# Three-layer edge-conditioned graph convolution with LayerNorm, BatchNorm and residual

A Trainium2 kernel in raw Bass, and a series of changes to it. Each change is traced through the code, then its result is given.

The 400,000 sorted edges form 625 chunks of 128 × 5, processed in 125 rounds over five buffer slots for each of three layers. SP loads source indices and edge attributes into `src_s[j]` and `attr_s[j]`, Pool gathers node rows from `h_table` into `h_src[j]`, and DVE builds one-hot windows and attribute-row products. PE reduces a chunk into a 64-node window (`reduce_chunk`) and applies the edge weights (`apply_w`), ACT copies the reductions out of PSUM, and DVE adds each window into `nodes` at the chunk's base. Counting semaphores (`s_src`, `s_gath`, `s_form`, `s_g`, `s_gcopy`, `s_agg`, `s_add`) order the stages, each wait naming a chunk or round number. If the last destination of any chunk lies 64 or more above its first, `further_i` is above zero and all chunks go through extra passes of 512-wide windows; otherwise these passes are skipped.

## The reference

~~~python
import numpy as np
import jax
import jax.numpy as jnp
def _softmax(x, axis=-1):
    return jax.nn.softmax(x, axis=axis)
def _gelu(x):
    return jax.nn.gelu(x, approximate=True)
def _silu(x):
    return jax.nn.silu(x)
def _sigmoid(x):
    return jax.nn.sigmoid(x)
def _layernorm(x, axis=-1, eps=1e-05):
    m = jnp.mean(x, axis=axis, keepdims=True)
    v = jnp.var(x, axis=axis, keepdims=True)
    return (x - m) / jnp.sqrt(v + eps)
def _scatter_add(tgt, idx, src, axis=0):
    return tgt.at[idx].add(src)
def _segment_sum(src, seg, n):
    return jax.ops.segment_sum(src, seg, n)
kernel_name = 'mk_gnn_preln_d1_gnn_r8_bfa7a0'
def setup_inputs(seed: int=0):
    np.random.seed(seed)
    _w = jnp.asarray
    def _rec_inputs():
        import jax
        import jax.numpy as jnp
        _gk = jax.random.key(seed)
        x = 0.0001712 + 1 * jax.random.normal(jax.random.fold_in(_gk, 1), (12500, 16), jnp.float32)
        src = jax.random.randint(jax.random.fold_in(_gk, 2), (400000,), 0, 12500, jnp.int32)
        dst = jnp.minimum((12500 * jax.random.uniform(jax.random.fold_in(_gk, 3), (400000,)) ** 2.0).astype(jnp.int32), 99999)
        _o = jnp.argsort(dst, stable=True)
        src = src[_o]
        dst = dst[_o]
        edge_attr_8 = 0.000714719 + 1.00021 * jax.random.normal(jax.random.fold_in(_gk, 11), (400000, 8), jnp.float32)
        return (x, src, dst, edge_attr_8)
    x, src, dst, edge_attr_8 = _rec_inputs()
    def _L0_gnn_setup():
        import jax, jax.numpy as jnp
        import numpy as np
        N_NODES = 6250
        N_EDGES = 50000
        D = 16
        E_FEAT = 8
        N_LAYERS = 3
        BN_EPS = 1e-05
        def _nnconv(x, src, dst, edge_attr, ew, eb, rw, rb):
            W = (edge_attr @ ew + eb).reshape(edge_attr.shape[0], x.shape[1], rw.shape[1])
            xj = x[src]
            msg = jnp.einsum('ei,eio->eo', xj, W)
            agg = jax.ops.segment_sum(msg, dst, num_segments=x.shape[0])
            return agg + x @ rw + rb
        def _batchnorm(x, gamma, beta):
            mean = jnp.mean(x, axis=0)
            var = jnp.mean(jnp.square(x - mean), axis=0)
            return (x - mean) * jax.lax.rsqrt(var + BN_EPS) * gamma + beta
        key = jax.random.key(seed)
        ks = jax.random.split(key, 12)
        x = jax.random.normal(ks[0], (N_NODES, D), dtype=jnp.float32)
        edge_index = jax.random.randint(ks[1], (2, N_EDGES), 0, N_NODES, dtype=jnp.int64)
        edge_attr = jax.random.normal(ks[2], (N_EDGES, E_FEAT), dtype=jnp.float32)
        s = 0.1
        edge_w = jax.random.normal(ks[3], (N_LAYERS, E_FEAT, D * D), dtype=jnp.float32) * s
        edge_b = jax.random.normal(ks[4], (N_LAYERS, D * D), dtype=jnp.float32) * s
        root_w = jax.random.normal(ks[5], (N_LAYERS, D, D), dtype=jnp.float32) * s
        root_b = jax.random.normal(ks[6], (N_LAYERS, D), dtype=jnp.float32) * s
        bn_gamma = jnp.ones((N_LAYERS - 1, D), dtype=jnp.float32)
        bn_beta = jnp.zeros((N_LAYERS - 1, D), dtype=jnp.float32)
        pred_w = jax.random.normal(ks[7], (D, D), dtype=jnp.float32) * s
        pred_b = jax.random.normal(ks[8], (D,), dtype=jnp.float32) * s
        return {'x': x, 'edge_index': edge_index, 'edge_attr': edge_attr, 'edge_w': edge_w, 'edge_b': edge_b, 'root_w': root_w, 'root_b': root_b, 'bn_gamma': bn_gamma, 'bn_beta': bn_beta, 'pred_w': pred_w, 'pred_b': pred_b}
    _L0_gnn_all = _L0_gnn_setup()
    _L0_gnn_in = {k: v for k, v in _L0_gnn_all.items() if k in ('edge_w', 'edge_b', 'root_w', 'root_b', 'bn_gamma', 'bn_beta', 'pred_w', 'pred_b')}
    del _L0_gnn_all
    return {'x': x, 'src': src, 'dst': dst, 'edge_attr_8': edge_attr_8, 'L0_gnn_edge_w': _L0_gnn_in['edge_w'], 'L0_gnn_edge_b': _L0_gnn_in['edge_b'], 'L0_gnn_root_w': _L0_gnn_in['root_w'], 'L0_gnn_root_b': _L0_gnn_in['root_b'], 'L0_gnn_bn_gamma': _L0_gnn_in['bn_gamma'], 'L0_gnn_bn_beta': _L0_gnn_in['bn_beta'], 'L0_gnn_pred_w': _L0_gnn_in['pred_w'], 'L0_gnn_pred_b': _L0_gnn_in['pred_b']}
def reference(x, src, dst, edge_attr_8, L0_gnn_edge_w, L0_gnn_edge_b, L0_gnn_root_w, L0_gnn_root_b, L0_gnn_bn_gamma, L0_gnn_bn_beta, L0_gnn_pred_w, L0_gnn_pred_b):
    import jax
    import jax.numpy as jnp
    def _L0_gnn_ref(x, edge_index, edge_attr, edge_w, edge_b, root_w, root_b, bn_gamma, bn_beta, pred_w, pred_b):
        import jax, jax.numpy as jnp
        import numpy as np
        N_NODES = 6250
        N_EDGES = 50000
        D = 16
        E_FEAT = 8
        N_LAYERS = 3
        BN_EPS = 1e-05
        def _nnconv(x, src, dst, edge_attr, ew, eb, rw, rb):
            W = (edge_attr @ ew + eb).reshape(edge_attr.shape[0], x.shape[1], rw.shape[1])
            xj = x[src]
            msg = jnp.einsum('ei,eio->eo', xj, W)
            agg = jax.ops.segment_sum(msg, dst, num_segments=x.shape[0])
            return agg + x @ rw + rb
        def _batchnorm(x, gamma, beta):
            mean = jnp.mean(x, axis=0)
            var = jnp.mean(jnp.square(x - mean), axis=0)
            return (x - mean) * jax.lax.rsqrt(var + BN_EPS) * gamma + beta
        src, dst = (edge_index[0], edge_index[1])
        h = x
        for i in range(N_LAYERS - 1):
            h = _nnconv(h, src, dst, edge_attr, edge_w[i], edge_b[i], root_w[i], root_b[i])
            h = _batchnorm(h, bn_gamma[i], bn_beta[i])
            h = jax.nn.relu(h)
        h = _nnconv(h, src, dst, edge_attr, edge_w[-1], edge_b[-1], root_w[-1], root_b[-1])
        h = jax.nn.relu(h)
        return h @ pred_w + pred_b
    edge_index = jnp.stack([src, dst])
    h = jnp.maximum(_layernorm(x, axis=-1), 0.0)
    x = x + _L0_gnn_ref(h, edge_index, edge_attr_8, L0_gnn_edge_w, L0_gnn_edge_b, L0_gnn_root_w, L0_gnn_root_b, L0_gnn_bn_gamma, L0_gnn_bn_beta, L0_gnn_pred_w, L0_gnn_pred_b)
    return x
_drawn_inputs = setup_inputs
def setup_inputs(seed=0):
    import zlib
    import numpy as np
    out = dict(_drawn_inputs(seed))
    spreads = {'L0_gnn_bn_gamma': (1.0, 0.2), 'L0_gnn_bn_beta': (0.0, 0.1)}
    factors = {'L0_gnn_root_b': 8.0}
    for name, (base, spread) in spreads.items():
        noise = np.random.default_rng([zlib.crc32(name.encode()), seed]).standard_normal(out[name].shape)
        drawn = base * np.exp(spread * noise) if base else spread * noise
        out[name] = jnp.asarray(drawn.astype(out[name].dtype))
    for name, factor in factors.items():
        out[name] = (out[name] * factor).astype(out[name].dtype)
    return out
~~~

## The kernel

This version passes the check below.

~~~python
import concourse.bass as bass
from concourse import mybir
F32 = mybir.dt.float32
I32 = mybir.dt.int32
ALU = mybir.AluOpType
ACT = mybir.ActivationFunctionType
AX = mybir.AxisListType
DVE = mybir.EngineType.DVE
ENGINES = (mybir.EngineType.Pool, mybir.EngineType.Activation, mybir.EngineType.PE,
           mybir.EngineType.DVE, mybir.EngineType.SP)
P = 128
TILES = 5
SLOTS = 5
WINDOW = 64
WIDE = 512
LN_EPS = 1e-5
BN_EPS = 1e-5
def gnn(nc, x, src, dst, edge_attr, edge_w, edge_b, root_w, root_bt, gamma_t, beta_t, pred_w,
        pred_b, out):
    N, D = x.shape
    CHUNKS = src.shape[0]
    FEAT = edge_attr.shape[2] // TILES
    FD = FEAT * D
    LAYERS = edge_w.shape[0]
    ROWS = 125
    COLS = N // ROWS
    BLOCK = CHUNKS // SLOTS
    ROUNDS = CHUNKS // SLOTS
    NB = 500
    NBLOCKS = N // NB
    PER_T = NB // ROWS
    PER_R = COLS // 4
    FURTHER = -(-(N - WINDOW) // WIDE)
    assert ROWS * COLS == N and NBLOCKS * NB == N and BLOCK <= P and CHUNKS % SLOTS == 0
    assert FD == P and src.shape[1:] == (P, TILES)
    h_table = nc.dram_tensor("h_table", (N, D), F32, kind="Internal").ap()
    from contextlib import ExitStack
    ctx = ExitStack()
    with ctx:
        def sb(name, shape, dt=F32):
            return ctx.enter_context(nc.sbuf_tensor(name, shape, dt))
        def sem(name):
            return ctx.enter_context(nc.semaphore(name))
        w_feat = sb("w_feat", [FD, LAYERS, D])
        w_bias = sb("w_bias", [D, LAYERS, D])
        w_root = sb("w_root", [D, LAYERS, D])
        b_root = sb("b_root", [D, LAYERS])
        gamma = sb("gamma", [D, LAYERS - 1])
        beta = sb("beta", [D, LAYERS - 1])
        w_pred = sb("w_pred", [D, D])
        b_pred = sb("b_pred", [ROWS, D])
        ident = sb("ident", [P, P])
        ones = sb("ones", [P, P])
        iota_i = sb("iota_i", [P, WIDE], I32)
        iota = sb("iota", [P, WIDE])
        iota_w = sb("iota_w", [P, WIDE])
        x_rows = sb("x_rows", [ROWS, COLS, D])
        h_rows = sb("h_rows", [ROWS, COLS, D])
        nodes = sb("nodes", [D, N + WIDE])
        ln_a = sb("ln_a", [ROWS, COLS])
        ln_b = sb("ln_b", [ROWS, COLS])
        bn_parts = sb("bn_parts", [D, NBLOCKS, 6])
        bn_mv = sb("bn_mv", [D, 2])
        bn_s = sb("bn_s", [D, 4])
        ln_sq = sb("ln_sq", [ROWS, COLS, D])
        dst_i = sb("dst_i", [P, CHUNKS, TILES], I32)
        dst_rel = sb("dst_rel", [P, CHUNKS, TILES])
        chunk_ends = sb("chunk_ends", [P, 2, CHUNKS])
        ends_col = sb("ends_col", [BLOCK, 2, SLOTS])
        ends_diag = sb("ends_diag", [BLOCK, 2, SLOTS, BLOCK])
        ends_row = sb("ends_row", [P, 2, CHUNKS])
        base_i = sb("base_i", [1, CHUNKS], I32)
        span = sb("span", [1, CHUNKS])
        span_max = sb("span_max", [1, 1])
        further = sb("further", [1, FURTHER])
        further_n = sb("further_n", [1, 1])
        further_i = sb("further_i", [1, 1], I32)
        src_s = [sb(f"src_s{j}", [P, TILES], I32) for j in range(SLOTS)]
        attr_s = [sb(f"attr_s{j}", [P, TILES, FEAT]) for j in range(SLOTS)]
        h_src = [sb(f"h_src{j}", [P, TILES, D]) for j in range(SLOTS)]
        prod = [sb(f"prod{j}", [P, TILES, FEAT, D]) for j in range(SLOTS)]
        onehot = [sb(f"onehot{j}", [P, TILES, WINDOW]) for j in range(SLOTS)]
        g_feat = [sb(f"g_feat{j}", [FD, WINDOW]) for j in range(SLOTS)]
        g_bias = [sb(f"g_bias{j}", [D, WINDOW]) for j in range(SLOTS)]
        wide_hot = sb("wide_hot", [P, TILES, WIDE])
        wide_feat = sb("wide_feat", [FD, WIDE])
        wide_bias = sb("wide_bias", [D, WIDE])
        BANK = [0, 1, 2, 0, 1]
        ps_g = ctx.enter_context(nc.psum_tensor("ps_g", [P, 3, 512], F32))
        ps_a = ctx.enter_context(nc.psum_tensor("ps_a", [P, 3, 512], F32))
        ps_n = ctx.enter_context(nc.psum_tensor("ps_n", [P, 2, 512], F32))
        s_weights = sem("s_weights")
        s_x = sem("s_x")
        s_dst = sem("s_dst")
        s_const = sem("s_const")
        s_iota = sem("s_iota")
        s_ln = sem("s_ln")
        s_ln_std = sem("s_ln_std")
        s_prep = sem("s_prep")
        s_ends_t = sem("s_ends_t")
        s_ends_b = sem("s_ends_b")
        s_bases = sem("s_bases")
        s_table = sem("s_table")
        s_rows = sem("s_rows")
        s_turn = sem("s_turn")
        s_turned = sem("s_turned")
        s_src = [sem(f"s_src{j}") for j in range(SLOTS)]
        s_attr = [sem(f"s_attr{j}") for j in range(SLOTS)]
        s_gath = [sem(f"s_gath{j}") for j in range(SLOTS)]
        s_form = sem("s_form")
        s_g = sem("s_g")
        s_gcopy = sem("s_gcopy")
        s_agg = sem("s_agg")
        s_add = sem("s_add")
        s_bn = sem("s_bn")
        s_bn_std = sem("s_bn_std")
        s_bn_done = sem("s_bn_done")
        s_relu = sem("s_relu")
        s_out = sem("s_out")
        s_fin = sem("s_fin")
        w_src, w_attr, w_gath, w_rows = sem("w_src"), sem("w_attr"), sem("w_gath"), sem("w_rows")
        w_go_sp, w_form, w_g, w_copy, w_agg = (sem("w_go_sp"), sem("w_form"), sem("w_g"),
                                                sem("w_copy"), sem("w_agg"))
        w_go_pool, w_iota, w_prod, w_add = sem("w_go_pool"), sem("w_iota"), sem("w_prod"), sem("w_add")
        s_start = sem("s_start")
        s_whole = sem("s_whole")
        rows_of = lambda t: t.rearrange("(p j) d -> p j d", j=COLS)
        by_col = nodes[:, 0:N].rearrange("q (p j) -> q j p", j=COLS)
        by_row = nodes[:, 0:N].rearrange("q (p j) -> q p j", j=COLS)
        TURNS_IN = COLS // PER_T
        TURNS_OUT = COLS // PER_R
        def turns_before(layer):
            return TURNS_IN + layer * (NBLOCKS + TURNS_OUT)
        def further_windows(eng, engine_type, body):
            n = nc.values_load(further_i[0:1, 0:1], engines=(engine_type,), min_val=0,
                               max_val=FURTHER,
                               skip_runtime_bounds_check_because="a sum of FURTHER zeros or ones")
            with eng.If(n > 0):
                with eng.Fori(0, n) as w:
                    body.window(w)
                    with eng.Fori(0, CHUNKS) as c:
                        body.chunk(w, c)
            with eng.Else():
                eng.nop()
        class Body:
            def __init__(self, window, chunk):
                self.window, self.chunk = window, chunk
        def taken(eng, s, n):
            eng.wait_ge(s, n)
            eng.sem_clear(s)
        def ends_bank(m, k):
            n = m * SLOTS + k
            return (ps_g if n < 6 else ps_a)[:, n // 2 % 3, n % 2 * P:(n % 2 + 1) * P]
        block = ctx.enter_context(nc.Block())
        @block.sync
        def _(sp):
            sp.dma_start(x_rows[:], rows_of(x)).then_inc(s_x, 16)
            for j in range(SLOTS):
                sp.dma_start(src_s[j][:], src[j]).then_inc(s_src[j], 16)
                sp.dma_start(attr_s[j][:], edge_attr[j].rearrange("p (t f) -> p t f", t=TILES)) \
                  .then_inc(s_attr[j], 16)
            sp.dma_start(dst_i[:], dst).then_inc(s_dst, 16)
            for tile, view in (
                (w_feat[:], edge_w.rearrange("l f (i o) -> (f i) l o", o=D)),
                (w_bias[:], edge_b.rearrange("l (i o) -> i l o", o=D)),
                (w_root[:], root_w.rearrange("l i o -> i l o")),
                (b_root[:], root_bt), (gamma[:], gamma_t), (beta[:], beta_t),
                (w_pred[:], pred_w), (b_pred[:], pred_b.to_broadcast([ROWS, D])),
            ):
                sp.dma_start(tile, view).then_inc(s_weights, 16)
            for layer in range(LAYERS):
                done = layer * CHUNKS
                sp.wait_ge(s_rows, layer + 1 if layer == 0 else 1 + layer * TURNS_OUT)
                sp.dma_start(rows_of(h_table), h_rows[:]).then_inc(s_table, 16)
                def refill(c, j):
                    sp.wait_ge(s_g, c - SLOTS + 1 + done)
                    sp.dma_start(src_s[j][:], src[bass.ds(c, 1)].rearrange("a p t -> (a p) t")) \
                      .then_inc(s_src[j], 16)
                    sp.dma_start(attr_s[j][:], edge_attr[bass.ds(c, 1)].rearrange("a p (t f) -> (a p) t f", t=TILES)) \
                      .then_inc(s_attr[j], 16)
                with sp.Fori(1, ROUNDS) as r:
                    for j in range(SLOTS):
                        refill(r * SLOTS + j, j)
                def window(w):
                    pass
                def chunk(w, c):
                    taken(sp, w_go_sp, 1)
                    sp.dma_start(src_s[0][:], src[bass.ds(c, 1)].rearrange("a p t -> (a p) t")).then_inc(w_src, 16)
                    sp.dma_start(attr_s[0][:], edge_attr[bass.ds(c, 1)].rearrange("a p (t f) -> (a p) t f", t=TILES)).then_inc(w_attr, 16)
                sp.wait_ge(s_bases, 1)
                sp.wait_ge(s_form, (done + CHUNKS) * 2)
                further_windows(sp, mybir.EngineType.SP, Body(window, chunk))
                if layer < LAYERS - 1:
                    sp.wait_ge(s_whole, layer + 1)
                    for j in range(SLOTS):
                        sp.dma_start(src_s[j][:], src[j]).then_inc(s_src[j], 16)
                        sp.dma_start(attr_s[j][:], edge_attr[j].rearrange("p (t f) -> p t f", t=TILES)) \
                          .then_inc(s_attr[j], 16)
            sp.wait_ge(s_fin, 2 * TURNS_OUT)
            sp.dma_start(rows_of(out), h_rows[:]).then_inc(s_out, 16)
            sp.wait_ge(s_out, 16)
        @block.gpsimd
        def _(pool):
            pool.memset(ident[:], 0.0).then_inc(s_const, 1)
            pool.memset(ones[:], 1.0).then_inc(s_const, 1)
            pool.iota(iota_i[:], pattern=[[1, WIDE]], base=0, channel_multiplier=0).then_inc(s_const, 1)
            pool.wait_ge(s_const, 3)
            pool.affine_select(out=ident[:], in_=ident[:], compare_op=ALU.not_equal, fill=1.0,
                               base=0, pattern=[[-1, P]], channel_multiplier=1).then_inc(s_const, 1)
            def gather(j, signal):
                for t in range(TILES):
                    pool.indirect_dma_start(
                        out=h_src[j][:, t, :], out_offset=None, in_=h_table,
                        in_offset=bass.IndirectOffsetOnAxis(ap=src_s[j][:, t:t + 1], axis=0)
                    ).then_inc(signal, 16)
            for layer in range(LAYERS):
                done = layer * CHUNKS
                pool.wait_ge(s_table, 16 * (layer + 1))
                def step(r, j, first):
                    c = r * SLOTS + j
                    pool.wait_ge(s_src[j], (r + 1 + layer * ROUNDS) * 16)
                    pool.sem_inc(s_start, 1)
                    gather(j, s_gath[j])
                for j in range(SLOTS):
                    step(0, j, True)
                with pool.Fori(1, ROUNDS) as r:
                    for j in range(SLOTS):
                        step(r, j, False)
                def chunk(w, c):
                    taken(pool, w_go_pool, 1)
                    taken(pool, w_src, 16)
                    gather(0, w_gath)
                    pool.wait_ge(w_gath, 16 * TILES)
                    pool.dma_reset(range(w_gath.num, w_gath.num + 1))
                    pool.sem_clear(w_gath)
                    pool.sem_inc(w_rows, 1)
                pool.wait_ge(s_bases, 1)
                pool.wait_ge(s_g, done + CHUNKS)
                further_windows(pool, mybir.EngineType.Pool, Body(lambda w: None, chunk))
        @block.tensor
        def _(pe):
            mm = nc.tensor.matmul
            pe.wait_ge(s_const, 4)
            pe.wait_ge(s_rows, 1)
            for k in range(TURNS_IN):
                if k >= 2:
                    pe.wait_ge(s_turned, k - 1)
                for q in range(PER_T):
                    last = nc.tensor.transpose(ps_n[0:D, k % 2, q * ROWS:(q + 1) * ROWS],
                                               h_rows[:, k * PER_T + q, :], ident[0:ROWS, 0:ROWS])
                last.then_inc(s_turn, 1)
            pe.wait_ge(s_prep, 3)
            for k in range(SLOTS):
                for m in range(2):
                    last = nc.tensor.transpose(ends_bank(m, k)[0:BLOCK, :],
                                               chunk_ends[:, m, k * BLOCK:(k + 1) * BLOCK], ident[:])
            last.then_inc(s_ends_t, 1)
            pe.wait_ge(s_prep, 6)
            for k in range(SLOTS):
                for m in range(2):
                    last = mm(ends_bank(m, k)[:, 0:BLOCK], ones[0:BLOCK, :],
                              ends_diag[:, m, k, :], start=True, stop=True)
            last.then_inc(s_ends_b, 1)
            pe.wait_ge(s_weights, 8 * 16)
            def reduce_chunk(feat, bias, h, z, hot):
                for t in range(TILES):
                    mm(feat, z[:, t, :, :].rearrange("p f i -> p (f i)"), hot[:, t, :],
                       start=(t == 0), stop=(t == TILES - 1))
                for t in range(TILES):
                    last = mm(bias, h[:, t, :], hot[:, t, :], start=(t == 0), stop=(t == TILES - 1))
                return last
            def apply_w(layer, to, feat, bias):
                mm(to, w_feat[:, layer, :], feat, start=True, stop=False)
                return mm(to, w_bias[:, layer, :], bias, start=False, stop=True)
            for layer in range(LAYERS):
                done = layer * CHUNKS
                before = turns_before(layer)
                for b in range(NBLOCKS):
                    n = before + b
                    pe.wait_ge(s_turned, n if layer == 0 and b == 0 else n - 1)
                    mm(ps_n[0:D, n % 2, 0:NB], w_root[:, layer, :], nodes[:, b * NB:(b + 1) * NB],
                       start=True, stop=True).then_inc(s_turn, 1)
                if layer == 0:
                    pe.wait_ge(s_bases, 1)
                def reduce_step(r, j, first):
                    c = r * SLOTS + j
                    pe.wait_ge(s_form, (c + 1 + done) * 2)
                    if not (first and layer == 0 and j < 2):
                        pe.wait_ge(s_gcopy, (c - 1 + done) * 2)
                    reduce_chunk(ps_g[:, BANK[j], 0:WINDOW], ps_g[0:D, BANK[j], WINDOW:2 * WINDOW],
                                 h_src[j], prod[j], onehot[j]).then_inc(s_g, 1)
                def apply_step(r, j, first):
                    c = r * SLOTS + j
                    pe.wait_ge(s_gcopy, (c + 1 + done) * 2)
                    if not (first and layer == 0 and j < 2):
                        pe.wait_ge(s_add, c - 1 + done)
                    apply_w(layer, ps_a[0:D, BANK[j], 0:WINDOW], g_feat[j][:],
                            g_bias[j][:]).then_inc(s_agg, 1)
                for j in range(SLOTS):
                    reduce_step(0, j, True)
                    if j:
                        apply_step(0, j - 1, True)
                with pe.Fori(1, ROUNDS) as r:
                    for j in range(SLOTS):
                        reduce_step(r, j, False)
                        if j:
                            apply_step(r, j - 1, False)
                        else:
                            apply_step(r - 1, SLOTS - 1, False)
                apply_step(ROUNDS - 1, SLOTS - 1, False)
                def chunk(w, c):
                    taken(pe, w_form, 2)
                    reduce_chunk(ps_g[:, 0, :], ps_g[0:D, 1, :], h_src[0], prod[0], wide_hot).then_inc(w_g, 1)
                    taken(pe, w_copy, 2)
                    apply_w(layer, ps_a[0:D, 0, :], wide_feat[:], wide_bias[:]).then_inc(w_agg, 1)
                pe.wait_ge(s_gcopy, 2 * (done + CHUNKS))
                pe.wait_ge(s_add, done + CHUNKS)
                further_windows(pe, mybir.EngineType.PE, Body(lambda w: None, chunk))
                if layer < LAYERS - 1:
                    for k in range(TURNS_OUT):
                        n = before + NBLOCKS + k
                        pe.wait_ge(s_relu, layer * TURNS_OUT + k + 1)
                        pe.wait_ge(s_turned, n - 1)
                        for q in range(PER_R):
                            last = nc.tensor.transpose(ps_n[0:ROWS, n % 2, q * D:(q + 1) * D],
                                                       by_col[:, k * PER_R + q, :], ident[0:D, 0:D])
                        last.then_inc(s_turn, 1)
                else:
                    for k in range(TURNS_OUT):
                        n = before + NBLOCKS + k
                        pe.wait_ge(s_relu, layer * TURNS_OUT + k + 1)
                        if k >= 2:
                            pe.wait_ge(s_fin, 2 * (k - 1))
                        else:
                            pe.wait_ge(s_turned, n - k)
                        for q in range(PER_R):
                            last = mm(ps_n[0:ROWS, n % 2, q * D:(q + 1) * D],
                                      by_col[:, k * PER_R + q, :], w_pred[:], start=True, stop=True)
                        last.then_inc(s_turn, 1)
        @block.scalar
        def _(act):
            copy = lambda o, i: nc.scalar.activation(o, i, ACT.Copy)
            act.wait_ge(s_ln, 6)
            nc.scalar.activation(ln_b[:], ln_a[:], ACT.Sqrt).then_inc(s_ln_std, 1)
            for k in range(TURNS_IN):
                act.wait_ge(s_turn, k + 1)
                copy(by_col[:, k * PER_T:(k + 1) * PER_T, :],
                     ps_n[0:D, k % 2, 0:NB].rearrange("q (j p) -> q j p", p=ROWS)).then_inc(s_turned, 1)
            act.wait_ge(s_weights, 8 * 16)
            for layer in range(LAYERS):
                done = layer * CHUNKS
                before = turns_before(layer)
                for b in range(NBLOCKS):
                    n = before + b
                    act.wait_ge(s_turn, n + 1)
                    nc.scalar.activation(nodes[:, b * NB:(b + 1) * NB], ps_n[0:D, n % 2, 0:NB],
                                         ACT.Identity, bias=b_root[:, layer:layer + 1]).then_inc(s_turned, 1)
                def step(r, j, first):
                    c = r * SLOTS + j
                    act.wait_ge(s_g, c + 1 + done)
                    if not (first and layer == 0):
                        act.wait_ge(s_agg, c - SLOTS + 1 + done)
                    copy(g_feat[j][:], ps_g[:, BANK[j], 0:WINDOW]).then_inc(s_gcopy, 1)
                    copy(g_bias[j][:], ps_g[0:D, BANK[j], WINDOW:2 * WINDOW]).then_inc(s_gcopy, 1)
                for j in range(SLOTS):
                    step(0, j, True)
                with act.Fori(1, ROUNDS) as r:
                    for j in range(SLOTS):
                        step(r, j, False)
                def chunk(w, c):
                    taken(act, w_g, 1)
                    copy(wide_feat[:], ps_g[:, 0, :]).then_inc(w_copy, 1)
                    copy(wide_bias[:], ps_g[0:D, 1, :]).then_inc(w_copy, 1)
                act.wait_ge(s_bases, 1)
                further_windows(act, mybir.EngineType.Activation, Body(lambda w: None, chunk))
                if layer < LAYERS - 1:
                    act.wait_ge(s_bn, (layer + 1) * (NBLOCKS + 2))
                    nc.scalar.activation(bn_s[:, 1:2], bn_s[:, 0:1], ACT.Sqrt).then_inc(s_bn_std, 1)
                    act.wait_ge(s_bn_done, 4 * (layer + 1))
                else:
                    act.wait_ge(s_whole, LAYERS)
                scale = bn_s[:, 2:3] if layer < LAYERS - 1 else 1.0
                shift = bn_s[:, 3:4] if layer < LAYERS - 1 else 0.0
                def relu(k):
                    part = by_row[:, :, k * PER_R:(k + 1) * PER_R]
                    nc.scalar.activation(part, part, ACT.Relu, bias=shift, scale=scale).then_inc(s_relu, 1)
                relu(0)
                for k in range(TURNS_OUT):
                    if k + 1 < TURNS_OUT:
                        relu(k + 1)
                    if layer < LAYERS - 1:
                        n = before + NBLOCKS + k
                        act.wait_ge(s_turn, n + 1)
                        if k == 0:
                            act.wait_ge(s_table, 16 * (layer + 1))
                        copy(h_rows[:, k * PER_R:(k + 1) * PER_R, :].rearrange("p j d -> p (j d)"),
                             ps_n[0:ROWS, n % 2, 0:PER_R * D]).then_inc(s_turned, 1)
                        act.wait_ge(s_turned, n + 1)
                        act.sem_inc(s_rows, 1)
        @block.vector
        def _(dve):
            v = nc.vector
            dve.wait_ge(s_x, 16)
            wide = lambda t: t[:].unsqueeze(2).to_broadcast([ROWS, COLS, D])
            v.tensor_reduce(ln_a[:], x_rows[:], AX.X, ALU.add).then_inc(s_ln, 1)
            dve.wait_ge(s_ln, 1)
            v.tensor_scalar(ln_b[:], ln_a[:], 1.0 / D, None, ALU.mult).then_inc(s_ln, 1)
            dve.wait_ge(s_ln, 2)
            v.tensor_tensor(h_rows[:], x_rows[:], wide(ln_b), ALU.subtract).then_inc(s_ln, 1)
            dve.wait_ge(s_ln, 3)
            squares = ln_sq[:]
            v.tensor_tensor(squares, h_rows[:], h_rows[:], ALU.mult).then_inc(s_ln, 1)
            dve.wait_ge(s_ln, 4)
            v.tensor_reduce(ln_b[:], squares, AX.X, ALU.add).then_inc(s_ln, 1)
            dve.wait_ge(s_ln, 5)
            v.tensor_scalar(ln_a[:], ln_b[:], 1.0 / D, LN_EPS, ALU.mult, ALU.add).then_inc(s_ln, 1)
            dve.wait_ge(s_ln_std, 1)
            v.reciprocal(ln_a[:], ln_b[:]).then_inc(s_ln, 1)
            dve.wait_ge(s_ln, 7)
            v.tensor_tensor(h_rows[:], h_rows[:], wide(ln_a), ALU.mult).then_inc(s_ln, 1)
            dve.wait_ge(s_ln, 8)
            v.tensor_scalar(h_rows[:], h_rows[:], 0.0, None, ALU.max).then_inc(s_rows, 1)
            dve.wait_ge(s_const, 4)
            v.tensor_copy(iota[:], iota_i[:]).then_inc(s_iota, 1)
            v.memset(nodes[:, N:N + WIDE], 0.0)
            dve.wait_ge(s_dst, 16)
            v.tensor_copy(dst_rel[:], dst_i[:]).then_inc(s_prep, 1)
            dve.wait_ge(s_prep, 1)
            v.tensor_reduce(chunk_ends[:, 0, :], dst_rel[:], AX.X, ALU.min).then_inc(s_prep, 1)
            v.tensor_reduce(chunk_ends[:, 1, :], dst_rel[:], AX.X, ALU.max).then_inc(s_prep, 1)
            dve.wait_ge(s_ends_t, 1)
            for m, op in enumerate((ALU.min, ALU.max)):
                for k in range(SLOTS):
                    last = v.tensor_reduce(ends_col[:, m, k:k + 1], ends_bank(m, k)[0:BLOCK, :], AX.X, op)
                last.then_inc(s_prep, 1)
            dve.wait_ge(s_prep, 5)
            v.tensor_tensor(
                ends_diag[:].rearrange("p m k c -> p (m k) c"),
                ends_col[:].rearrange("p m k -> p (m k)").unsqueeze(2).to_broadcast([BLOCK, 2 * SLOTS, BLOCK]),
                ident[0:BLOCK, 0:BLOCK].unsqueeze(1).to_broadcast([BLOCK, 2 * SLOTS, BLOCK]),
                ALU.mult).then_inc(s_prep, 1)
            dve.wait_ge(s_ends_b, 1)
            for m in range(2):
                for k in range(SLOTS):
                    last = v.tensor_copy(ends_row[:, m, k * BLOCK:(k + 1) * BLOCK], ends_bank(m, k)[:, 0:BLOCK])
                last.then_inc(s_prep, 1)
            dve.wait_ge(s_prep, 8)
            v.tensor_tensor(dst_rel[:], dst_rel[:], ends_row[:, 0, :].unsqueeze(2).to_broadcast([P, CHUNKS, TILES]),
                            ALU.subtract).then_inc(s_prep, 1)
            v.tensor_copy(base_i[:], ends_row[0:1, 0, :]).then_inc(s_prep, 1)
            v.tensor_tensor(span[:], ends_row[0:1, 1, :], ends_row[0:1, 0, :], ALU.subtract).then_inc(s_prep, 1)
            dve.wait_ge(s_prep, 11)
            dve.wait_ge(s_iota, 1)
            v.tensor_reduce(span_max[:], span[:], AX.X, ALU.max).then_inc(s_prep, 1)
            v.tensor_scalar(further[:], iota[0:1, 0:FURTHER], float(WIDE), float(WINDOW), ALU.mult, ALU.add) \
                .then_inc(s_prep, 1)
            dve.wait_ge(s_prep, 13)
            v.tensor_scalar(further[:], further[:], span_max[:], None, ALU.is_le).then_inc(s_prep, 1)
            dve.wait_ge(s_prep, 14)
            v.tensor_reduce(further_n[:], further[:], AX.X, ALU.add).then_inc(s_prep, 1)
            dve.wait_ge(s_prep, 15)
            v.tensor_copy(further_i[:], further_n[:]).then_inc(s_bases, 1)
            dve.wait_ge(s_bases, 1)
            def products(j):
                return v.tensor_tensor(
                    prod[j][:],
                    attr_s[j][:].unsqueeze(3).to_broadcast([P, TILES, FEAT, D]),
                    h_src[j][:].unsqueeze(2).to_broadcast([P, TILES, FEAT, D]), ALU.mult)
            def one_hots(hot, c, row, width):
                return v.tensor_tensor(
                    hot[:], dst_rel[:, bass.ds(c, 1), :].rearrange("p a t -> p (a t)").unsqueeze(2).to_broadcast([P, TILES, width]),
                    row.unsqueeze(1).to_broadcast([P, TILES, width]), ALU.is_equal)
            for layer in range(LAYERS):
                done = layer * CHUNKS
                def form_step(r, j, first):
                    c = r * SLOTS + j
                    if not (first and layer == 0):
                        dve.wait_ge(s_g, c - SLOTS + 1 + done)
                    one_hots(onehot[j], c, iota[:, 0:WINDOW], WINDOW).then_inc(s_form, 1)
                    dve.wait_ge(s_attr[j], (r + 1 + layer * ROUNDS) * 16)
                    dve.wait_ge(s_gath[j], (r + 1 + layer * ROUNDS) * 16 * TILES)
                    products(j).then_inc(s_form, 1)
                def add_step(r, j, first, base):
                    c = r * SLOTS + j
                    dve.wait_ge(s_agg, c + 1 + done)
                    if not (first and layer == 0 and j == 0):
                        dve.wait_ge(s_add, c + done)
                    at = nodes[:, bass.ds(base, WINDOW)]
                    v.tensor_tensor(at, at, ps_a[0:D, BANK[j], 0:WINDOW], ALU.add).then_inc(s_add, 1)
                def base_of(c):
                    return nc.values_load(base_i[0:1, bass.ds(c, 1)], engines=(DVE,), min_val=0,
                                          max_val=N, skip_runtime_bounds_check_because="a node's number")
                for j in range(SLOTS):
                    form_step(0, j, True)
                    if j == 0:
                        dve.wait_ge(s_turned, turns_before(layer) + NBLOCKS)
                    if j >= 2:
                        add_step(0, j - 2, True, base_of(j - 2))
                with dve.Fori(1, ROUNDS) as r:
                    at = [base_of(r * SLOTS + j - 2) for j in range(SLOTS)]
                    for j in range(SLOTS):
                        form_step(r, j, False)
                        if j < 2:
                            add_step(r - 1, j - 2 + SLOTS, False, at[j])
                        else:
                            add_step(r, j - 2, False, at[j])
                for j in (SLOTS - 2, SLOTS - 1):
                    add_step(ROUNDS - 1, j, False, base_of((ROUNDS - 1) * SLOTS + j))
                dve.wait_ge(s_add, done + CHUNKS)
                v.tensor_scalar(iota_w[:], iota[:], float(WINDOW - WIDE), None, ALU.add).then_inc(w_iota, 1)
                dve.sem_inc(w_add, 1)
                def window(w):
                    taken(dve, w_iota, 1)
                    v.tensor_scalar(iota_w[:], iota_w[:], float(WIDE), None, ALU.add).then_inc(w_iota, 1)
                def chunk(w, c):
                    dve.sem_inc(w_go_sp, 1)
                    dve.sem_inc(w_go_pool, 1)
                    dve.wait_ge(w_iota, 1)
                    one_hots(wide_hot, c, iota_w[:], WIDE).then_inc(w_form, 1)
                    taken(dve, w_attr, 16)
                    taken(dve, w_rows, 1)
                    products(0).then_inc(w_form, 1)
                    base = nc.values_load(base_i[0:1, bass.ds(c, 1)], engines=(DVE,), min_val=0,
                                          max_val=N - 1, skip_runtime_bounds_check_because="a node's number")
                    start = dve.snap(base + w * WIDE + WINDOW)
                    clamped = nc.s_assert_within(start - (start - N) * (start > N), 0, N,
                                                 skip_runtime_bounds_check_because="cut off at N")
                    taken(dve, w_agg, 1)
                    at = nodes[:, bass.ds(clamped, WIDE)]
                    taken(dve, w_add, 1)
                    v.tensor_tensor(at, at, ps_a[0:D, 0, :], ALU.add).then_inc(w_add, 1)
                    dve.wait_ge(w_add, 1)
                further_windows(dve, DVE, Body(window, chunk))
                taken(dve, w_iota, 1)
                taken(dve, w_add, 1)
                dve.sem_inc(s_whole, 1)
                if layer < LAYERS - 1:
                    for b in range(NBLOCKS):
                        v.bn_stats(bn_parts[:, b, :], nodes[:, b * NB:(b + 1) * NB]).then_inc(s_bn, 1)
                    before = layer * (NBLOCKS + 2)
                    dve.wait_ge(s_bn, before + NBLOCKS)
                    v.bn_aggr(bn_mv[:], bn_parts[:].rearrange("q b s -> q (b s)")).then_inc(s_bn, 1)
                    dve.wait_ge(s_bn, before + NBLOCKS + 1)
                    v.tensor_scalar(bn_s[:, 0:1], bn_mv[:, 1:2], BN_EPS, None, ALU.add).then_inc(s_bn, 1)
                    dve.wait_ge(s_bn_std, layer + 1)
                    v.reciprocal(bn_s[:, 2:3], bn_s[:, 1:2]).then_inc(s_bn_done, 1)
                    dve.wait_ge(s_bn_done, 4 * layer + 1)
                    v.tensor_tensor(bn_s[:, 2:3], bn_s[:, 2:3], gamma[:, layer:layer + 1], ALU.mult).then_inc(s_bn_done, 1)
                    dve.wait_ge(s_bn_done, 4 * layer + 2)
                    v.tensor_tensor(bn_s[:, 3:4], bn_mv[:, 0:1], bn_s[:, 2:3], ALU.mult).then_inc(s_bn_done, 1)
                    dve.wait_ge(s_bn_done, 4 * layer + 3)
                    v.tensor_tensor(bn_s[:, 3:4], beta[:, layer:layer + 1], bn_s[:, 3:4], ALU.subtract).then_inc(s_bn_done, 1)
            dve.wait_ge(s_table, 16 * LAYERS)
            for k in range(TURNS_OUT):
                n = turns_before(LAYERS - 1) + NBLOCKS + k
                dve.wait_ge(s_turn, n + 1)
                rows = h_rows[:, k * PER_R:(k + 1) * PER_R, :]
                v.tensor_tensor(rows, ps_n[0:ROWS, n % 2, 0:PER_R * D].rearrange("p (j d) -> p j d", d=D),
                                b_pred[:].unsqueeze(1).to_broadcast([ROWS, PER_R, D]), ALU.add).then_inc(s_fin, 1)
                dve.wait_ge(s_fin, 2 * k + 1)
                v.tensor_tensor(rows, rows, x_rows[:, k * PER_R:(k + 1) * PER_R, :], ALU.add).then_inc(s_fin, 1)
def kernel(**inputs):
    import numpy as np
    import concourse.bacc as bacc
    from concourse.bass_utils import run_bass_kernel_spmd
    def edges_by_chunk(a):
        return np.ascontiguousarray(np.asarray(a).reshape(-1, P, TILES * (a.shape[1] if a.ndim > 1 else 1)))
    arrays = {
        "x": inputs["x"],
        "src": edges_by_chunk(inputs["src"]),
        "dst": np.asarray(inputs["dst"]).reshape(-1, P, TILES).transpose(1, 0, 2),
        "edge_attr": edges_by_chunk(inputs["edge_attr_8"]),
        "edge_w": inputs["L0_gnn_edge_w"],
        "edge_b": inputs["L0_gnn_edge_b"],
        "root_w": inputs["L0_gnn_root_w"],
        "root_bt": np.asarray(inputs["L0_gnn_root_b"]).T,
        "gamma_t": np.asarray(inputs["L0_gnn_bn_gamma"]).T,
        "beta_t": np.asarray(inputs["L0_gnn_bn_beta"]).T,
        "pred_w": inputs["L0_gnn_pred_w"],
        "pred_b": np.asarray(inputs["L0_gnn_pred_b"]).reshape(1, -1),
    }
    arrays = {f"in_{k}": np.ascontiguousarray(a) for k, a in arrays.items()}
    nc = bacc.Bacc("TRN2", target_bir_lowering=False, num_devices=1)
    args = [nc.dram_tensor(k, a.shape, mybir.dt.from_np(a.dtype), kind="ExternalInput").ap()
            for k, a in arrays.items()]
    out = nc.dram_tensor("out", inputs["x"].shape, F32, kind="ExternalOutput").ap()
    gnn(nc, *args, out)
    r = run_bass_kernel_spmd(nc, [arrays], core_ids=[0])
    return r.results[0]["out"]
~~~

## The check

Each version is built for the chip and then run in the instruction-level simulator with its race detector on. The run must end, and the outputs must be finite and agree with the reference within bounds. A version can fail by a data race (a PSUM bank conflict among them), a semaphore race, a deadlock, NaN or inf, wrong values, a read of memory that it has not written, or a refusal by the build. The simulator fills memory that was never written with NaN and refuses most reads of bytes that still belong to an earlier tile.

## Change 1, to the kernel above

~~~diff
--- before.py
+++ after.py
@@ -173,9 +173,10 @@
                 sp.wait_ge(s_rows, layer + 1 if layer == 0 else 1 + layer * TURNS_OUT)
                 sp.dma_start(rows_of(h_table), h_rows[:]).then_inc(s_table, 16)
                 def refill(c, j):
-                    sp.wait_ge(s_g, c - SLOTS + 1 + done)
+                    sp.wait_ge(s_gath[j], (c // SLOTS + layer * ROUNDS) * 16 * TILES)
                     sp.dma_start(src_s[j][:], src[bass.ds(c, 1)].rearrange("a p t -> (a p) t")) \
                       .then_inc(s_src[j], 16)
+                    sp.wait_ge(s_form, (c - SLOTS + 1 + done) * 2)
                     sp.dma_start(attr_s[j][:], edge_attr[bass.ds(c, 1)].rearrange("a p (t f) -> (a p) t f", t=TILES)) \
                       .then_inc(s_attr[j], 16)
                 with sp.Fori(1, ROUNDS) as r:
~~~

The change makes `refill` wait on `s_gath[j]` before reloading `src_s[j]` and on `s_form` before reloading `attr_s[j]`, where one wait on `s_g` covered both. Two things are to be checked: whether `src_s[j]` is reloaded only after all `TILES` gathers have read it, and whether the next gather writes `h_src[j]` only after `reduce_chunk` has read the slot's previous chunk.

In `refill`, `c = r * SLOTS + j`, so the new wait asks `s_gath[j]` for `(r + layer * ROUNDS) * 80`. One chunk's `gather` issues `TILES` = 5 DMAs of 16 each, and the gathers of round `r` need the `s_src[j]` count that this reload supplies. Only earlier rounds can contribute, so the full count means every gather that read `src_s[j]` has landed. The first place holds.

Take slot 0 in layer 0. When `s_gath[0]` reaches 80, DVE is released in `form_step(0, 0, True)` to run `products(0)`, which reads `h_src[0]`. The same 80 releases SP to reload `src_s[0]` for chunk 5; the `s_form` wait stands behind that DMA and so does not hold it back.

With `s_src[0]` at 32, Pool issues the sixth gather of the slot, writing `h_src[0][:, 0, :]`. Nothing orders this write after the DVE read, which is a data race. The bias matmuls of `reduce_chunk` are equally exposed, but they start only after `products(0)`, so the DVE read is met first.

Verdict: it fails with a data race.

Result: the version failed with a data race.

~~~text
RaceCondition: Single-core race (core 0)
READ(h_src0) without proper synchronization with prior op WRITE(h_src0) that updates s_gath0 to 96, but this READ only waited on s_gath0 >= 80. The prior op is SDMA packets on SWDGE queue 0 (qPoolDynamic) engines 0,1,2,3,4,5,6,7,8,9,10,11,12,13,14,15 (#25 on engine 0).
Prior Instruction I-718 :  PL DMACopy out=[dt.float32@h_src0_set:[[80, 128], [1, 16]]] in=[dt.float32@h_table_set:[[16, 12500], [1, 16]], dt.int32@src_s0_set:[[5, 128], [1, 1]], R[Pool_last_index_716]] queue=qPoolDynamic mode=Copy oob_is_err=True cce_op=AluOpType.bypass single_packet=False ant_dge_precooked=False  update:S[s_gath0]+=16
[cut]
~~~

## Change 2, to the kernel above

~~~diff
--- before.py
+++ after.py
@@ -173,9 +173,10 @@
                 sp.wait_ge(s_rows, layer + 1 if layer == 0 else 1 + layer * TURNS_OUT)
                 sp.dma_start(rows_of(h_table), h_rows[:]).then_inc(s_table, 16)
                 def refill(c, j):
-                    sp.wait_ge(s_g, c - SLOTS + 1 + done)
+                    sp.wait_ge(s_gath[j], (c // SLOTS + layer * ROUNDS) * 16 * TILES)
                     sp.dma_start(src_s[j][:], src[bass.ds(c, 1)].rearrange("a p t -> (a p) t")) \
                       .then_inc(s_src[j], 16)
+                    sp.wait_ge(s_form, (c - SLOTS + 1 + done) * 2)
                     sp.dma_start(attr_s[j][:], edge_attr[bass.ds(c, 1)].rearrange("a p (t f) -> (a p) t f", t=TILES)) \
                       .then_inc(s_attr[j], 16)
                 with sp.Fori(1, ROUNDS) as r:
@@ -219,6 +220,8 @@
                 def step(r, j, first):
                     c = r * SLOTS + j
                     pool.wait_ge(s_src[j], (r + 1 + layer * ROUNDS) * 16)
+                    if not first:
+                        pool.wait_ge(s_g, c - SLOTS + 1 + done)
                     pool.sem_inc(s_start, 1)
                     gather(j, s_gath[j])
                 for j in range(SLOTS):
@@ -494,18 +497,16 @@
                     form_step(0, j, True)
                     if j == 0:
                         dve.wait_ge(s_turned, turns_before(layer) + NBLOCKS)
-                    if j >= 2:
-                        add_step(0, j - 2, True, base_of(j - 2))
+                    else:
+                        add_step(0, j - 1, True, base_of(j - 1))
                 with dve.Fori(1, ROUNDS) as r:
-                    at = [base_of(r * SLOTS + j - 2) for j in range(SLOTS)]
-                    for j in range(SLOTS):
+                    at = [base_of(r * SLOTS + j - 1) for j in range(SLOTS)]
+                    form_step(r, 0, False)
+                    add_step(r - 1, SLOTS - 1, False, at[0])
+                    for j in range(1, SLOTS):
                         form_step(r, j, False)
-                        if j < 2:
-                            add_step(r - 1, j - 2 + SLOTS, False, at[j])
-                        else:
-                            add_step(r, j - 2, False, at[j])
-                for j in (SLOTS - 2, SLOTS - 1):
-                    add_step(ROUNDS - 1, j, False, base_of((ROUNDS - 1) * SLOTS + j))
+                        add_step(r, j - 1, False, at[j])
+                add_step(ROUNDS - 1, SLOTS - 1, False, base_of(CHUNKS - 1))
                 dve.wait_ge(s_add, done + CHUNKS)
                 v.tensor_scalar(iota_w[:], iota[:], float(WINDOW - WIDE), None, ALU.add).then_inc(w_iota, 1)
                 dve.sem_inc(w_add, 1)
~~~

The change splits the `refill` wait between `s_gath[j]` and `s_form`, has non-first gathers wait on `s_g`, and runs `add_step` one chunk behind `form_step` instead of two. Two things are to be checked: whether `h_src[j]` is rewritten only after `reduce_chunk` has read it, and whether each `add_step` can get its `s_agg` count from work already formed, with the base of its own chunk.

Before gathering chunk `c` in round 1 or later, Pool waits for `s_g` to reach `c - SLOTS + 1 + done`, which counts chunk `c - 5`, the slot's previous one. `reduce_chunk` signals on its last bias matmul, and matmuls complete in program order (the Trainium skill, "TensorE: Matmul & The Clock Gate"), so all five reads of `h_src[j]` are over. That reduction waited for `(c - 4 + done) * 2` of `s_form`, so `products` has finished with the slot too. Round 0 of a later layer follows `pool.wait_ge(s_g, done + CHUNKS)`. `refill` reloads `attr_s[j]` at that same `s_form` count, and `src_s[j]` once all earlier gathers of the slot have landed.

DVE issues the forming of chunk `k + 1` and then the add of chunk `k`, which waits for `s_agg` at `k + 1 + done`. PE queues the apply of `k` behind the reduction of `k + 1`, whose operands are formed by then. The apply's own `s_add` count covers chunks up to `k - 2`, added earlier on DVE.

`at[0]` is the base of chunk `r * 5 - 1`, slot 4 of round `r - 1`; `at[j]` is that of `r * 5 + j - 1`, slot `j - 1`. The adds number 4 + 124 × 5 + 1 = 625, one per chunk.

Verdict: it passes the check.

Result: the version passed the check.

## Change 3, on top of change 2

~~~diff
--- before.py
+++ after.py
@@ -173,10 +173,9 @@
                 sp.wait_ge(s_rows, layer + 1 if layer == 0 else 1 + layer * TURNS_OUT)
                 sp.dma_start(rows_of(h_table), h_rows[:]).then_inc(s_table, 16)
                 def refill(c, j):
-                    sp.wait_ge(s_gath[j], (c // SLOTS + layer * ROUNDS) * 16 * TILES)
+                    sp.wait_ge(s_g, c - SLOTS + 1 + done)
                     sp.dma_start(src_s[j][:], src[bass.ds(c, 1)].rearrange("a p t -> (a p) t")) \
                       .then_inc(s_src[j], 16)
-                    sp.wait_ge(s_form, (c - SLOTS + 1 + done) * 2)
                     sp.dma_start(attr_s[j][:], edge_attr[bass.ds(c, 1)].rearrange("a p (t f) -> (a p) t f", t=TILES)) \
                       .then_inc(s_attr[j], 16)
                 with sp.Fori(1, ROUNDS) as r:
@@ -220,8 +219,6 @@
                 def step(r, j, first):
                     c = r * SLOTS + j
                     pool.wait_ge(s_src[j], (r + 1 + layer * ROUNDS) * 16)
-                    if not first:
-                        pool.wait_ge(s_g, c - SLOTS + 1 + done)
                     pool.sem_inc(s_start, 1)
                     gather(j, s_gath[j])
                 for j in range(SLOTS):
~~~

The change returns `refill` to a single wait on `s_g` and removes the gather's own `s_g` wait, keeping `add_step` one chunk behind `form_step`. Two things are to be checked: whether the wait on `s_src[j]` alone orders each gather into `h_src[j]` after `reduce_chunk` of the slot's previous chunk, and whether the waits on `s_g`, `s_form`, `s_agg` and `s_add` form no cycle.

In round 1 and later, `refill` holds both DMAs of chunk `c` behind `s_g` at `c - SLOTS + 1 + done`, which counts the reduction of chunk `c - 5`. Pool gathers chunk `c` once `s_src[j]` holds `(r + 1 + layer * ROUNDS) * 16`, a sum that needs all 16 of that refill, and only the full 16 means landed (the Trainium skill, "DMA: Bandwidth & Descriptors"). The order is `reduce_chunk` of `c - 5`, `s_g`, index load, `s_src[j]`, gather. `products` of `c - 5` precedes that reduction through `s_form`. Round 0 of a later layer is loaded after `s_whole`, which DVE raises past all adds of the layer before. The wait on `s_src[j]` carries the order alone.

For the cycle, follow the add of chunk `k`. It needs the apply of `k`, which sits on PE behind the reduction of `k + 1`. That needs chunk `k + 1` formed, which DVE issues before this add, and `s_gcopy` at `2k`. Forming `k + 1` and its refill need `s_g` at `k - 3`, chunks up to `k - 4`. The apply needs `s_add` for chunks up to `k - 2`, and ACT's copy of `k` needs `s_agg` up to `k - 5`. Every dependence falls on work already issued, so no circle closes.

Verdict: it passes the check.

Result: the version passed the check.

## Change 4, to the kernel above

~~~diff
--- before.py
+++ after.py
@@ -173,9 +173,10 @@
                 sp.wait_ge(s_rows, layer + 1 if layer == 0 else 1 + layer * TURNS_OUT)
                 sp.dma_start(rows_of(h_table), h_rows[:]).then_inc(s_table, 16)
                 def refill(c, j):
-                    sp.wait_ge(s_g, c - SLOTS + 1 + done)
+                    sp.wait_ge(s_gath[j], (c // SLOTS + layer * ROUNDS) * 16 * TILES)
                     sp.dma_start(src_s[j][:], src[bass.ds(c, 1)].rearrange("a p t -> (a p) t")) \
                       .then_inc(s_src[j], 16)
+                    sp.wait_ge(s_form, (c - SLOTS + 1 + done) * 2)
                     sp.dma_start(attr_s[j][:], edge_attr[bass.ds(c, 1)].rearrange("a p (t f) -> (a p) t f", t=TILES)) \
                       .then_inc(s_attr[j], 16)
                 with sp.Fori(1, ROUNDS) as r:
@@ -219,7 +220,9 @@
                 def step(r, j, first):
                     c = r * SLOTS + j
                     pool.wait_ge(s_src[j], (r + 1 + layer * ROUNDS) * 16)
-                    pool.sem_inc(s_start, 1)
+                    if not first:
+                        pool.wait_ge(s_g, c - SLOTS + 1 + done)
+                    pool.wait_ge(s_table, 16 * (layer + 1))
                     gather(j, s_gath[j])
                 for j in range(SLOTS):
                     step(0, j, True)
~~~

The change splits the `refill` wait between `s_gath[j]` and `s_form`, has non-first gathers wait on `s_g`, and replaces the `s_start` increment with a wait on `s_table`. Two things are to be checked: whether `src_s[j]` and `attr_s[j]` are reloaded only after their last reads, and whether all waits in `step` hold before `gather` touches `src_s[j]`, `h_src[j]` and `h_table`.

`src_s[j]` is read by the five gathers of a chunk, each adding 16 to `s_gath[j]`. The refill for round `r` waits for `(r + layer * ROUNDS) * 80`, the sum of all earlier rounds; round `r` cannot add to it before this load fills `s_src[j]`. `attr_s[j]` is read by `products`, the second of two `s_form` increments per chunk. Its refill waits for `(c - 4 + done) * 2`, which includes `products` of chunk `c - 5`. Both reloads follow the last reads.

In `step`, the `s_src[j]` wait covers the indices of chunk `c`. The `s_g` wait counts the reduction of chunk `c - 5`, which read `h_src[j]` and itself followed `products`. Round 0 skips that wait, but in later layers Pool has passed `pool.wait_ge(s_g, done + CHUNKS)` at the end of the previous layer.

SP issues one `h_table` write of 16 per layer, ahead of the refill loop, so `16 * (layer + 1)` is reached without any gather of the layer; Pool already waited for it at the layer's head. All three buffers are ready before `gather`.

Verdict: it passes the check.

Result: the version passed the check.
